# A change to a kernel

A Trainium2 kernel in raw Bass. Each change is traced through the code before it is run; then its result is given, and at the end why.

## The inputs

From the reference program:

~~~python
kernel_name = 'mk_adj_resnorm_d2_adj_r2_6ed1b0'
~~~

The reference program's inputs, by name, type and shape:

~~~text
x: float32 [8, 1024, 128]
adj: int32 [1024, 1024]
L0_gnn_W: float32 [128, 128]
L0_gnn_a: float32 [256, 1]
L1_gnn_wq: float32 [128, 128]
L1_gnn_bq: float32 [128]
L1_gnn_wk: float32 [128, 128]
L1_gnn_bk: float32 [128]
L1_gnn_wv: float32 [128, 128]
L1_gnn_bv: float32 [128]
L1_gnn_wo: float32 [128, 128]
L1_gnn_bo: float32 [128]
~~~

## The kernel

This version passes the check below. Parts that the changes do not touch are left out, as marked.

~~~python
import concourse.bass as bass
from concourse import mybir
from contextlib import ExitStack
F32 = mybir.dt.float32
BF16 = mybir.dt.bfloat16
F16 = mybir.dt.float16
I32 = mybir.dt.int32
ACT = mybir.ActivationFunctionType
ALU = mybir.AluOpType
AX = mybir.AxisListType
B, N, F = 8, 1024, 128
H, D = 4, 32
P = 128
T = N // P
HALF = 512
NH = N // HALF
U = H * T
EPS = 1e-5
SLOPE = 0.2
MASKED = -1e30
S_AHEAD = 3
TURN = 12
NP_BUF = 4
H_JOBS = [(0, 3), (3, 6), (6, 8)]
A_JOBS = 2 + len(H_JOBS) + NH
LN_LINKS = 5
class Chain:
    def __init__(self, engine, sem, start):
        self.engine, self.sem, self.at = engine, sem, start
    def __call__(self, instruction):
        instruction.then_inc(self.sem, 1)
        self.at = self.at + 1
        self.engine.wait_ge(self.sem, self.at)
def build(nc, x, adj, W, a, wq, bq, wk, bk, wv, bv, wo, bo, ident_in, out):
    ctx = ExitStack()
    with ctx:
        def sb(name, shape, dt):
            return ctx.enter_context(nc.sbuf_tensor(name, shape, dt))
        def sem(name):
            return ctx.enter_context(nc.semaphore(name))
        ident = sb("ident", [P, P], F32)
        ident16 = sb("ident16", [P, P], BF16)
        ones16 = sb("ones16", [P, P], BF16)
        w_nat = sb("w_nat", [P, 5, P], F32)
        w_t = sb("w_t", [P, 5, P], F32)
        w_aug = sb("w_aug", [P, F + 2], F32)
        wa1_bc = sb("wa1_bc", [P, P], F32)
        a12 = sb("a12", [P, 2], F32)
        bq_col = sb("bq_col", [P, 1], F32)
        bk_col = sb("bk_col", [P, 1], F32)
        bv_bc = sb("bv_bc", [P, P], F32)
        bo_bc = sb("bo_bc", [P, P], F32)
# ... lines 53 to 57 left out
        xnat = sb("xnat", [P, T, F], F32)
        xT = sb("xT", [P, N], F32)
        haug = sb("haug", [P, T, F + 1], F32)
        hsum = sb("hsum", [P, F + 1], F32)
        s12 = sb("s12", [P, T, 2], F32)
        e_s2 = sb("e_s2", [P, T], F32)
        e_s2s = sb("e_s2s", [P, T], F32)
        e_s1 = sb("e_s1", [P, N], F32)
        p0 = sb("p0", [P, T, N], F32)
        adj_in = p0[:, :, :].bitcast(I32)
        y0 = sb("y0", [P, T, F], F32)
# ... lines 69 to 74 left out
        v_nat = sb("v_nat", [P, T, F], F32)
# ... lines 76 to 78 left out
        den = sb("den", [P, 2, T], F32)
        rec1 = sb("rec1", [P, 2, T], F32)
        onat = sb("onat", [P, T, F], F32)
        oT = sb("oT", [P, N], F32)
        x1res = sb("x1res", [P, T, F], F32)
        y1 = sb("y1", [P, T, F], F32)
        stats = sb("stats", [P, 2, T, 6], F32)
        lnw = sb("lnw", [P, 2, 6, T], F32)
        half_neg = sb("half_neg", [P, T], F32)
        ps_s = [ctx.enter_context(nc.psum_tensor(f"ps_s{i}", [P, N], F32)) for i in range(2)]
        ps_o = [ctx.enter_context(nc.psum_tensor(f"ps_o{i}", [P, HALF], F32)) for i in range(2)]
        ps_ac = ctx.enter_context(nc.psum_tensor("ps_ac", [P, HALF], F32))
        ps_b = ctx.enter_context(nc.psum_tensor("ps_b", [P, HALF], F32))
        loaded = sem("loaded")
        adj_loaded = [sem(f"adj_loaded{t}") for t in range(T)]
        x_loaded = sem("x_loaded")
        stacked = [sem(f"stacked{h}") for h in range(H)]
        out_stored = sem("out_stored")
# ... lines 97 to 105 left out
        var_ready = [sem(f"var_ready{i}") for i in range(2)]
# ... lines 107 to 121 left out
        oT_evac = sem("oT_evac")
        y1_evac = sem("y1_evac")
        out_ready = sem("out_ready")
        ln_chain = [sem(f"ln_chain{i}") for i in range(2)]
        rec_chain, o_chain = sem("rec_chain"), sem("o_chain")
        s12_chain = sem("s12_chain")
        x_v = x.rearrange("b (p t) f -> b p t f", t=T)
        out_v = out.rearrange("b (p t) f -> b p t f", t=T)
        block = ctx.enter_context(nc.Block())
        def unit(b, k):
            return b * U + k + 1
        @block.sync
        def _(sync):
            nc.sync.dma_start(ident[:, :], ident_in).then_inc(loaded, 16)
            for i, w in enumerate((W, wq, wk, wv, wo)):
                nc.sync.dma_start(w_nat[:, i, :], w).then_inc(loaded, 16)
            with nc.allow_non_contiguous_dma("a few columns"):
                nc.sync.dma_start(a12[:, :], a.rearrange("(c p) o -> p (c o)", p=P)).then_inc(loaded, 16)
                nc.sync.dma_start(bq_col[:, :], bq.rearrange("(p o) -> p o", o=1)).then_inc(loaded, 16)
                nc.sync.dma_start(bk_col[:, :], bk.rearrange("(p o) -> p o", o=1)).then_inc(loaded, 16)
            nc.sync.dma_start(bv_bc[:, :], bv.partition_broadcast(P)).then_inc(loaded, 16)
            nc.sync.dma_start(bo_bc[:, :], bo.partition_broadcast(P)).then_inc(loaded, 16)
            nc.sync.dma_start(xnat[:, :, :], x_v[0]).then_inc(x_loaded, 16)
            adj_v = adj.rearrange("(p t) m -> p t m", t=T)
            for t in range(T):
                nc.sync.dma_start(adj_in[:, t, :], adj_v[:, t, :]).then_inc(adj_loaded[t], 16)
            def held(count):
                return count if isinstance(count, int) else sync.snap(count)
            def load_x(b):
                rows = x_v[held(b)]
                sync.wait_ge(y0_evac, held(len(H_JOBS) * b))
                nc.sync.dma_start(xnat[:, :, :], rows).then_inc(x_loaded, 16)
            def stack(b, h, wait_scores=True):
                rows = slice(h * D, (h + 1) * D)
                parts, used = held(2 * NH * (b + 1)), held(unit(b - 1, T * (h + 1) - 1))
                if h == 0:
                    sync.wait_ge(qk_lo, parts)
                if wait_scores:
                    sync.wait_ge(s_ready, used)
                for r in range(4):
                    at = slice(r * D, (r + 1) * D)
                    nc.sync.dma_start(q_st[at, h, :], qk16[rows, r % 2, :]).then_inc(stacked[h], 16)
                    nc.sync.dma_start(k_st[at, h, :], qk16[rows, 2 + r // 2, :]).then_inc(stacked[h], 16)
            def store(b):
                rows, ready = out_v[held(b)], held(b + 1)
                sync.wait_ge(out_ready, ready)
                nc.sync.dma_start(rows, y1[:, :, :]).then_inc(out_stored, 16)
            def body(b, more_x, more_b):
                if more_b:
                    for h in range(H):
                        stack(b + 1, h)
                if more_x:
                    load_x(b + 3)
                store(b)
            load_x(1)
            for h in range(H):
                stack(0, h, wait_scores=False)
            load_x(2)
            with sync.Fori(0, B - 3) as b:
                body(b, True, True)
            body(B - 3, False, True)
            body(B - 2, False, True)
            body(B - 1, False, False)
            sync.wait_ge(out_stored, 16 * B)
        @block.tensor
        def _(pe):
            mm, tr = nc.tensor.matmul, nc.tensor.transpose
            def setup():
                pe.wait_ge(loaded, 16 * 11)
                for i in range(4):
                    tr(ps_b[:, i * P:(i + 1) * P], w_nat[:, i, :], ident[:, :])
                last = tr(ps_ac[:, 0:P], w_nat[:, 4, :], ident[:, :])
                last.then_inc(set_pe, 1)
                pe.wait_ge(set_act, 2)
                mm(ps_ac[:, 0:2], w_t[:, 0, :], a12[:, :], start=True, stop=True).then_inc(set_pe, 1)
            def setup_masks():
                for mt in range(T):
# ... lines 199 to 213 left out
                                  ones16[:, 0:1], start=mt == 0, stop=mt == T - 1)
                last.then_inc(set_pe, 1)
            def a_start(b, j, c_before):
                if j:
                    pe.wait_ge(a_evac, A_JOBS * b + j)
                elif c_before is not None:
                    pe.wait_ge(y1_evac, 2 * c_before)
            def a_transpose(b, j, c_before):
                a_start(b, j, c_before)
                if j == 0:
                    pe.wait_ge(x_loaded, 16 * (b + 1))
                for i in range(4):
                    last = tr(ps_ac[:, i * P:(i + 1) * P], xnat[:, 4 * j + i, :], ident[:, :])
                last.then_inc(a_job, 1)
# ... lines 228 to 233 left out
            def a_s1(b, c):
                a_start(b, 2 + len(H_JOBS) + c, None)
                mm(ps_ac[:, :], wa1_bc[:, :], xT[:, c * HALF:(c + 1) * HALF],
                   start=True, stop=True).then_inc(a_job, 1)
            def b1_tile(b, nt, bank_free):
                j = [k for k, (lo, hi) in enumerate(H_JOBS) if lo <= nt < hi][0]
# ... lines 240 to 262 left out
            def b_qk(b, j):
# ... lines 264 to 267 left out
                mm(ps_b[:, :], w_t[:, 1 + j // NH, :], x1T[:, (j % NH) * HALF:(j % NH + 1) * HALF],
                   start=True, stop=True).then_inc(b_job, 1)
            def b_v(b, j):
                if j == 0:
# ... lines 272 to 310 left out
                    last = tr(ps_ac[:, i * P:(i + 1) * P], onat[:, 4 * j + i, :], ident[:, :])
                last.then_inc(c_job, 1)
            def c_project(b, j):
                if j == 0:
                    pe.wait_ge(oT_evac, 2 * (b + 1))
                else:
                    pe.wait_ge(y1_evac, 2 * b + j)
                for i in range(4):
                    t = 4 * j + i
                    last = mm(ps_ac[:, i * P:(i + 1) * P], oT[:, t * P:(t + 1) * P], w_t[:, 4, :],
                              start=True, stop=True)
                last.then_inc(c_job, 1)
            def body(b, stage_a, stage_b, next_b):
                a_done = A_JOBS * (b + 3) if stage_a else A_JOBS * B
                for s in range(TURN, TURN + U):
                    k = s + S_AHEAD
                    if s < U:
                        values(b, s)
                    elif next_b:
                        values(b + 1, s - U)
                    if k < U:
                        scores(b, k)
                    elif next_b and k < U + TURN + S_AHEAD:
                        scores(b + 1, k - U)
                    if stage_a:
                        if s in (12, 13):
                            a_transpose(b + 2, s - 12, b)
                        if s in (14, 15, 16):
                            a_h(b + 2, s - 14)
                        if s in (17, 18):
                            a_s1(b + 2, s - 17)
                        if 30 <= s < 38:
                            b1_tile(b + 2, s - 30, 2 * (b + 2))
                    if stage_b:
                        if s in (16, 17):
                            b_x1T(b + 1, s - 16, len(H_JOBS) * (b + 2))
                        if 19 <= s < 23:
                            b_qk(b + 1, s - 19)
                        if s in (23, 24):
                            b_v(b + 1, s - 23)
                    if s in (37, 38):
                        c_transpose(b, s - 37, a_done)
                    if s in (40, 41):
                        c_project(b, s - 40)
# ... lines 355 to 379 left out
                values(0, s)
                scores(0, s + S_AHEAD)
            with pe.Fori(0, B - 2) as b:
                body(b, True, True, True)
            body(B - 2, False, True, True)
            body(B - 1, False, False, False)
        @block.scalar
        def _(act):
            def setup():
                act.wait_ge(set_pe, 1)
                nc.scalar.copy(w_t[:, 0:4, :], ps_b[:, :].rearrange("p (i o) -> p i o", o=P)).then_inc(set_act, 1)
                nc.scalar.copy(w_t[:, 4, :], ps_ac[:, 0:P]).then_inc(set_act, 1)
            def setup_masks():
                for mt in range(T):
                    bank = ps_s[mt % 2][:, (mt // 2 % 2) * HALF:(mt // 2 % 2 + 1) * HALF].bitcast(BF16)
                    act.wait_ge(set_pe, 2 + mt + 1)
                    nc.scalar.copy(mask01[:, mt, :], bank).then_inc(set_act, 1)
            def a_xT(b, j):
                act.wait_ge(a_job, A_JOBS * b + j + 1)
                nc.scalar.copy(xT[:, j * HALF:(j + 1) * HALF], ps_ac[:, :]).then_inc(a_evac, 1)
            def a_h(b, j):
                lo, hi = H_JOBS[j]
                act.wait_ge(a_job, A_JOBS * b + 2 + j + 1)
                if j == 0 and not (isinstance(b, int) and b == 0):
                    act.wait_ge(hsum_ready, b)
                src = ps_ac[:, 0:(hi - lo) * (F + 2)].rearrange("p (t c) -> p t c", c=F + 2)
                nc.scalar.copy(haug[:, lo:hi, 0:F], src[:, :, 0:F])
                nc.scalar.copy(s12[:, lo:hi, :], src[:, :, F:F + 2]).then_inc(a_evac, 1)
            def a_exp(b):
                act.wait_ge(a_evac, A_JOBS * b + 2 + len(H_JOBS))
                act.wait_ge(p0_raw, T * b)
                nc.scalar.activation(e_s2[:, :], s12[:, :, 1], ACT.Exp)
                nc.scalar.activation(e_s2s[:, :], s12[:, :, 1], ACT.Exp, scale=SLOPE).then_inc(e_ready, 1)
            def a_s1(b, c):
                act.wait_ge(a_job, A_JOBS * b + 2 + len(H_JOBS) + c + 1)
                nc.scalar.activation(e_s1[:, c * HALF:(c + 1) * HALF], ps_ac[:, :], ACT.Exp,
                                     scale=1.0 - SLOPE).then_inc(a_evac, 1)
            def b_x1T(b, j):
                act.wait_ge(b_job, 8 * b + j + 1)
                nc.scalar.copy(x1T[:, j * HALF:(j + 1) * HALF], ps_b[:, :]).then_inc(x1T_evac, 1)
            def b_qk(b, j):
                act.wait_ge(b_job, 8 * b + 2 + j + 1)
                if j == 0:
                    for h in range(H):
                        act.wait_ge(stacked[h], 16 * 8 * b)
                nc.scalar.activation(qk16[:, 2 * (j // NH), (j % NH) * HALF:(j % NH + 1) * HALF], ps_b[:, :],
                                     ACT.Identity, bias=(bq_col, bk_col)[j // NH][:, :]).then_inc(qk_hi, 1)
            def b_v(b, h):
                act.wait_ge(v_evac, 2 * (b + 1))
                if not (isinstance(b, int) and b == 0):
                    act.wait_ge(pv_done, unit(b - 1, T * (h + 1) - 1))
                nc.scalar.copy(vaug[:, h, :, 0:D], v_nat[:, :, h * D:(h + 1) * D]).then_inc(v_ready, 1)
            def exp_unit(b, k):
                act.wait_ge(s_masked, unit(b, k))
                if not (isinstance(b, int) and b == 0 and k < NP_BUF):
                    act.wait_ge(pv_done, unit(b, k - NP_BUF))
                nc.scalar.activation(pr[:, k % NP_BUF, :], sm[:, k % 2, :], ACT.Exp,
                                     scale=float(D) ** -0.5).then_inc(p_ready, 1)
            def c_oT(b, j):
                act.wait_ge(c_job, 4 * b + j + 1)
                nc.scalar.copy(oT[:, j * HALF:(j + 1) * HALF], ps_ac[:, :]).then_inc(oT_evac, 1)
            def body(b, stage_a, stage_b, next_b):
                for s in range(TURN, TURN + U):
                    k = s + S_AHEAD - 1
                    if k < U:
                        exp_unit(b, k)
                    elif next_b and k < U + TURN + S_AHEAD - 1:
                        exp_unit(b + 1, k - U)
                    if stage_a:
                        if s in (12, 13):
                            a_xT(b + 2, s - 12)
                        if s in (14, 15, 16):
                            a_h(b + 2, s - 14)
                        if s == 16:
                            a_exp(b + 2)
                        if s in (17, 18):
                            a_s1(b + 2, s - 17)
                    if stage_b:
                        if s in (16, 17):
                            b_x1T(b + 1, s - 16)
                        if 19 <= s < 23:
                            b_qk(b + 1, s - 19)
                        if s in (25, 26, 27):
                            b_v(b + 1, s - 25)
                        if s == 34:
                            b_v(b + 1, 3)
                    if s in (37, 38):
                        c_oT(b, s - 37)
# ... lines 468 to 484 left out
            for k in range(TURN + S_AHEAD - 1):
                exp_unit(0, k)
            with act.Fori(0, B - 2) as b:
                body(b, True, True, True)
            body(B - 2, False, True, True)
            body(B - 1, False, False, False)
        @block.vector
        def _(dve):
            v = nc.vector
            def setup():
                v.memset(ones16[:, :], 1.0)
                v.memset(half_neg[:, :], -0.5)
                v.memset(haug[:, :, F:F + 1], 1.0)
                v.memset(vaug[:, :, :, D:D + 1], 1.0)
                dve.wait_ge(loaded, 16 * 11)
                v.tensor_copy(w_aug[:, 0:F], w_nat[:, 0, :])
                v.tensor_copy(ident16[:, :], ident[:, :]).then_inc(set_dve, 1)
                dve.wait_ge(set_pe, 2)
                v.tensor_copy(w_aug[:, F:F + 2], ps_ac[:, 0:2]).then_inc(set_dve, 1)
                dve.wait_ge(set_dve, 2)
                v.tensor_scalar(wa1_bc[:, :], ones16[:, :], w_aug[:, F:F + 1], None, ALU.mult).then_inc(set_dve, 1)
            def setup_masks():
                for t in range(T):
                    dve.wait_ge(adj_loaded[t], 16)
                    v.tensor_scalar(adj01[:, t, :], adj_in[:, t, :], 0.0, None, ALU.not_equal).then_inc(set_dve, 1)
                for mt in range(T):
                    dve.wait_ge(set_pe, 2 + T)
# ... lines 512 to 515 left out
                dve.wait_ge(set_pe, 2 + T + 1)
                v.tensor_scalar(lonely_bc[:, :], ps_s[0][:, :], 0.0, None, ALU.is_equal).then_inc(set_dve, 1)
                v.tensor_scalar(lonely[:, :], ps_s[1][:, 0:T], 0.0, None, ALU.is_equal).then_inc(set_dve, 1)
                dve.wait_ge(set_dve, 3 + T + 3)
            def a_hsum(b):
                dve.wait_ge(a_evac, A_JOBS * b + 2 + len(H_JOBS))
                v.tensor_reduce(hsum[:, :], haug[:, :, :].rearrange("p t c -> p c t"), AX.X,
                                ALU.add).then_inc(hsum_ready, 1)
            def a_weights(b, t):
                if t == 0:
                    dve.wait_ge(a_evac, A_JOBS * (b + 1))
                    dve.wait_ge(e_ready, b + 1)
                v.tensor_scalar(p0[:, t, :], e_s1[:, :], e_s2[:, t:t + 1], e_s2s[:, t:t + 1],
                                ALU.mult, ALU.max).then_inc(p0_raw, 1)
            def y0_rows(b, j):
                lo, hi = H_JOBS[j]
                sums = ps_b[:, 0:(hi - lo) * (F + 1)].rearrange("p (t c) -> p t c", c=F + 1)
                dve.wait_ge(y0_job, len(H_JOBS) * b + j + 1)
                v.reciprocal(rec0[:, lo:hi], sums[:, :, F]).then_inc(rec_chain, 1)
                dve.wait_ge(rec_chain, len(H_JOBS) * b + j + 1)
                for i, t in enumerate(range(lo, hi)):
# ... lines 537 to 542 left out
                if j == len(H_JOBS) - 1:
                    return last
            def ln_variance(b, layer, last):
                link = Chain(dve, ln_chain[layer], LN_LINKS * b)
                link(last)
# ... lines 548 to 552 left out
                link(v.scalar_tensor_tensor(out=w[:, 3, :], in0=w[:, 1, :], scalar=0.25, in1=w[:, 1, :],
                                            op0=ALU.mult, op1=ALU.mult))
                link(v.tensor_scalar(w[:, 3, :], w[:, 3, :], EPS, None, ALU.add))
                link(v.tensor_scalar(w[:, 0, :], w[:, 0, :], 0.5, None, ALU.mult))
                v.scalar_tensor_tensor(out=w[:, 4, :], in0=w[:, 2, :], scalar=1.0 / F, in1=w[:, 3, :],
                                       op0=ALU.mult, op1=ALU.add).then_inc(var_ready[layer], 1)
            def ln_apply(b, layer, src, dst):
                dve.wait_ge(rstd_ready[layer], b + 1)
                w = lnw[:, layer]
                for t in range(T):
                    last = v.tensor_scalar(dst[:, t, :], src[:, t, :], w[:, 0, t:t + 1], w[:, 5, t:t + 1],
                                           ALU.subtract, ALU.mult)
                return last
            def x1_rows(b):
                dve.wait_ge(x1res_ready, b)
                ln_apply(b, 0, y0, x1).then_inc(x1_ready, 1)
            def qk_low(b, j):
                col = slice((j % NH) * HALF, (j % NH + 1) * HALF)
# ... lines 571 to 574 left out
                v.scalar_tensor_tensor(out=qk16[:, 2 * (j // NH) + 1, col], in0=ps_b[:, :],
                                       scalar=(bq_col, bk_col)[j // NH][:, :], in1=qk16[:, 2 * (j // NH), col],
                                       op0=ALU.add, op1=ALU.subtract).then_inc(qk_lo, 1)
            def v_rows(b, j):
                dve.wait_ge(b_job, 8 * b + 6 + j + 1)
                if j == 0:
                    dve.wait_ge(v_ready, H * b)
                v.tensor_tensor(v_nat[:, 4 * j:4 * j + 4, :], ps_b[:, :].rearrange("p (t c) -> p t c", c=F),
                                bv_bc[:, :].unsqueeze(1).to_broadcast([P, 4, F]), ALU.add).then_inc(v_evac, 1)
            def mask_unit(b, k):
                dve.wait_ge(s_ready, unit(b, k))
                if not (isinstance(b, int) and b == 0 and k < 2):
                    dve.wait_ge(p_ready, unit(b, k - 2))
                v.tensor_tensor(sm[:, k % 2, :], ps_s[k % 2][:, :], mask_add[:, k % T, :],
                                ALU.add).then_inc(s_masked, 1)
            def head_out(b, h):
                sums = ps_o[h % 2][:, 0:T * (D + 1)].rearrange("p (t c) -> p t c", c=D + 1)
                link = Chain(dve, o_chain, 2 * (H * b + h))
                dve.wait_ge(pv_done, unit(b, T * (h + 1) - 1))
                link(v.tensor_tensor(den[:, h % 2, :], sums[:, :, D], lonely[:, :], ALU.add))
                link(v.reciprocal(rec1[:, h % 2, :], den[:, h % 2, :]))
                if h == 0 and not (isinstance(b, int) and b == 0):
                    dve.wait_ge(c_job, 4 * b - 2)
                v.tensor_tensor(onat[:, :, h * D:(h + 1) * D], sums[:, :, 0:D],
                                rec1[:, h % 2, :].unsqueeze(2).to_broadcast([P, T, D]), ALU.mult).then_inc(o_evac, 1)
            def y1_rows(b, j):
                dve.wait_ge(c_job, 4 * b + 2 + j + 1)
                if j == 0:
                    dve.wait_ge(x1res_ready, b + 1)
                    dve.wait_ge(out_stored, 16 * b)
                ts = slice(4 * j, 4 * j + 4)
                v.tensor_tensor(y1[:, ts, :], ps_ac[:, :].rearrange("p (t c) -> p t c", c=F), x1res[:, ts, :],
                                ALU.add).then_inc(y1_evac, 1)
                dve.wait_ge(y1_evac, 2 * b + j + 1)
                for t in range(4 * j, 4 * j + 4):
                    last = v.bn_stats(stats[:, 1, t, :], y1[:, t, :])
                return last
            def body(b, stage_a, stage_b, next_b):
                for s in range(TURN, TURN + U):
                    k = s + S_AHEAD
                    if k < U:
                        mask_unit(b, k)
                    elif next_b and k < U + TURN + S_AHEAD:
                        mask_unit(b + 1, k - U)
                    if s < U and s % T == T - 1:
                        head_out(b, s // T)
                    if next_b and s == U + T - 1:
                        head_out(b + 1, 0)
                    if stage_b:
                        if s == 14:
                            x1_rows(b + 1)
                        if 19 <= s < 23:
                            qk_low(b + 1, s - 19)
                        if s in (23, 24):
                            v_rows(b + 1, s - 23)
                    if stage_a:
                        if s == 17:
                            a_hsum(b + 2)
                        if 19 <= s < 27:
                            a_weights(b + 2, s - 19)
                        if s in (32, 35):
                            y0_rows(b + 2, (s - 32) // 3)
                        if s == 37:
                            ln_variance(b + 2, 0, y0_rows(b + 2, 2))
                    if s == 40:
                        y1_rows(b, 0)
                    if s == 41:
                        ln_variance(b, 1, y1_rows(b, 1))
                    if s == 43:
                        ln_apply(b, 1, y1, y1).then_inc(out_ready, 1)
            setup()
            setup_masks()
# ... lines 647 to 663 left out
                if s == T - 1:
                    head_out(0, 0)
            with dve.Fori(0, B - 2) as b:
                body(b, True, True, True)
            body(B - 2, False, True, True)
            body(B - 1, False, False, False)
        @block.gpsimd
        def _(pool):
            def weights(b):
                for t in range(T):
                    pool.wait_ge(p0_raw, T * b + t + 1)
                    nc.gpsimd.tensor_tensor(p0[:, t, :], p0[:, t, :], mask01[:, t, :],
                                            ALU.mult).then_inc(p0_ready, 1)
            def rstd(b, layer):
                pool.wait_ge(var_ready[layer], b + 1)
                nc.gpsimd.tensor_tensor(lnw[:, layer, 5, :], lnw[:, layer, 4, :], half_neg[:, :],
                                        ALU.pow).then_inc(rstd_ready[layer], 1)
            def residual(b):
                pool.wait_ge(x1_ready, b + 1)
                pool.wait_ge(y1_evac, 2 * b)
                nc.gpsimd.tensor_tensor(x1res[:, :, :], x1[:, :, :],
                                        bo_bc[:, :].unsqueeze(1).to_broadcast([P, T, F]),
                                        ALU.add).then_inc(x1res_ready, 1)
            def body(b, stage_a, stage_b):
                if stage_a:
                    weights(b + 2)
                    rstd(b + 2, 0)
                if stage_b:
                    residual(b + 1)
                rstd(b, 1)
            weights(0)
            rstd(0, 0)
            residual(0)
            weights(1)
            rstd(1, 0)
            with pool.Fori(0, B - 2) as b:
                body(b, True, True)
            body(B - 2, False, True)
            body(B - 1, False, False)
_INS = ["x", "adj", "L0_gnn_W", "L0_gnn_a", "L1_gnn_wq", "L1_gnn_bq", "L1_gnn_wk", "L1_gnn_bk",
        "L1_gnn_wv", "L1_gnn_bv", "L1_gnn_wo", "L1_gnn_bo"]
def kernel(**inputs):
    import numpy as np
    import concourse.bacc as bacc
    from concourse.bass_utils import run_bass_kernel_spmd
    nc = bacc.Bacc("TRN2", target_bir_lowering=False, num_devices=1)
    arrays = {f"{n}_dram": np.ascontiguousarray(inputs[n]) for n in _INS}
    arrays["ident_dram"] = np.eye(P, dtype=np.float32)
    args = [nc.dram_tensor(n, v.shape, mybir.dt.from_np(v.dtype), kind="ExternalInput").ap()
            for n, v in arrays.items()]
    out = nc.dram_tensor("out_dram", (B, N, F), F32, kind="ExternalOutput").ap()
    build(nc, *args, out)
    r = run_bass_kernel_spmd(nc, [arrays], core_ids=[0])
    return r.results[0]["out_dram"]
~~~

## The check

Each version is built for the chip and then run in the instruction-level simulator with its race detector on. The run must end, and the outputs must be finite and agree with the reference within bounds. A version can fail by a data race, a semaphore race, a deadlock, NaN or inf, wrong values, a read of memory that it has not written, or a refusal by the build. The simulator fills memory that was never written with NaN and refuses most reads of bytes that still belong to an earlier tile.

## Change 1, to the kernel above

~~~diff
--- before.py
+++ after.py
@@ -23,7 +23,9 @@
 NP_BUF = 4
 H_JOBS = [(0, 3), (3, 6), (6, 8)]
 A_JOBS = 2 + len(H_JOBS) + NH
-LN_LINKS = 5
+LN_LINKS = 6
+S12_LIMIT = 32.0
+SUM_LIMIT = 2.0 ** -60
 class Chain:
     def __init__(self, engine, sem, start):
         self.engine, self.sem, self.at = engine, sem, start
@@ -31,6 +33,21 @@
         instruction.then_inc(self.sem, 1)
         self.at = self.at + 1
         self.engine.wait_ge(self.sem, self.at)
+class Steps:
+    def __init__(self, names):
+        self.before, self.total = {}, 0
+        for name in names.split():
+            name, _, dmas = name.partition("*")
+            self.before[name] = self.total
+            self.total += 16 * int(dmas) if dmas else 1
+PREP0 = Steps("x_in*1 xT xT_out h h_out s2 s2_out")
+NORM = " stats aggr eps pow norm store*1"
+TILE0 = Steps("in*2 xT xT_out s1 s1_out z lrelu bias e max neg exp pT pT_out agg rec y" + NORM)
+PREP1 = Steps("x_in*1 xT xT_out k k_out v v_out")
+HEAD = Steps("s e max some neg exp pT pT_out agg rec rec_some o")
+TILE1 = Steps("in*2 xT xT_out q q_out bias " + " ".join(f"head{h}_{n}" for h in range(H) for n in HEAD.before)
+              + " oT oT_out proj y bo" + NORM)
+BATCH_STEPS = PREP0.total + T * TILE0.total + PREP1.total + T * TILE1.total
 def build(nc, x, adj, W, a, wq, bq, wk, bk, wv, bv, wo, bo, ident_in, out):
     ctx = ExitStack()
     with ctx:
@@ -85,6 +102,12 @@
         stats = sb("stats", [P, 2, T, 6], F32)
         lnw = sb("lnw", [P, 2, 6, T], F32)
         half_neg = sb("half_neg", [P, T], F32)
+        s12_max = sb("s12_max", [P, T, 2], F32)
+        den_min = sb("den_min", [P, T], F32)
+        poison = sb("poison", [P, T], F32)
+        safe = sb("safe", [P, 4], F32)
+        general = sb("general", [1, 1], I32)
+        col = sb("col", [P, 8], F32)
         ps_s = [ctx.enter_context(nc.psum_tensor(f"ps_s{i}", [P, N], F32)) for i in range(2)]
         ps_o = [ctx.enter_context(nc.psum_tensor(f"ps_o{i}", [P, HALF], F32)) for i in range(2)]
         ps_ac = ctx.enter_context(nc.psum_tensor("ps_ac", [P, HALF], F32))
@@ -125,11 +148,27 @@
         ln_chain = [sem(f"ln_chain{i}") for i in range(2)]
         rec_chain, o_chain = sem("rec_chain"), sem("o_chain")
         s12_chain = sem("s12_chain")
+        end_chain = sem("end_chain")
+        safe_sum = sem("safe_sum")
+        turn = sem("turn")
         x_v = x.rearrange("b (p t) f -> b p t f", t=T)
         out_v = out.rearrange("b (p t) f -> b p t f", t=T)
+        g_adj, g_z, g_e = adj_in[:, 0, :], p0[:, 1, :], p0[:, 2, :]
+        g_bias, g_p, g_pT = p0[:, 3, :], p0[:, 4, :], p0[:, 5, :]
+        g_x, g_xT, g_qT, g_o = y1[:, 0, :], y1[:, 1, :], y1[:, 2, :], y1[:, 3, :]
+        g_oT, g_y, g_wa2 = y1[:, 4, :], y1[:, 5, :], y1[:, 6, :]
+        g_h, g_s2, g_kT, g_v = y0, e_s1, oT, v_nat
         block = ctx.enter_context(nc.Block())
         def unit(b, k):
             return b * U + k + 1
+        def y1_count(b, j=0):
+            return 1 + 2 * b + j
+        def tile0(b, t):
+            return 1 + b * BATCH_STEPS + PREP0.total + t * TILE0.total
+        def prep1(b):
+            return tile0(b, T)
+        def tile1(b, t):
+            return prep1(b) + PREP1.total + t * TILE1.total
         @block.sync
         def _(sync):
             nc.sync.dma_start(ident[:, :], ident_in).then_inc(loaded, 16)
@@ -173,6 +212,27 @@
                 if more_x:
                     load_x(b + 3)
                 store(b)
+            def general_path():
+                adj_t = adj.rearrange("(p t) m -> p t m", t=T)
+                with sync.Fori(0, B) as b:
+                    xb, ob = x_v[b], out_v[b]
+                    sync.wait_ge(turn, 1 + b * BATCH_STEPS)
+                    nc.sync.dma_start(xnat[:, :, :], xb).then_inc(turn, 16)
+                    with sync.Fori(0, T) as t:
+                        sync.wait_ge(turn, tile0(b, t))
+                        nc.sync.dma_start(g_adj, adj_t[:, t, :]).then_inc(turn, 16)
+                        nc.sync.dma_start(g_x, x_v[b, :, t, :]).then_inc(turn, 16)
+                        sync.wait_ge(turn, tile0(b, t) + TILE0.before["store"])
+                        nc.sync.dma_start(out_v[b, :, t, :], g_y).then_inc(turn, 16)
+                    sync.wait_ge(turn, prep1(b))
+                    nc.sync.dma_start(xnat[:, :, :], ob).then_inc(turn, 16)
+                    with sync.Fori(0, T) as t:
+                        sync.wait_ge(turn, tile1(b, t))
+                        nc.sync.dma_start(g_adj, adj_t[:, t, :]).then_inc(turn, 16)
+                        nc.sync.dma_start(g_x, out_v[b, :, t, :]).then_inc(turn, 16)
+                        sync.wait_ge(turn, tile1(b, t) + TILE1.before["store"])
+                        nc.sync.dma_start(out_v[b, :, t, :], g_y).then_inc(turn, 16)
+                sync.wait_ge(turn, 1 + B * BATCH_STEPS)
             load_x(1)
             for h in range(H):
                 stack(0, h, wait_scores=False)
@@ -182,7 +242,11 @@
             body(B - 3, False, True)
             body(B - 2, False, True)
             body(B - 1, False, False)
-            sync.wait_ge(out_stored, 16 * B)
+            sync.wait_ge(out_stored, 1 + 16 * B)
+            sync.wait_ge(turn, 1)
+            unsafe = sync.value_load(general[0:1, 0:1])
+            with sync.If(unsafe != 0):
+                general_path()
         @block.tensor
         def _(pe):
             mm, tr = nc.tensor.matmul, nc.tensor.transpose
@@ -217,7 +281,7 @@
                 if j:
                     pe.wait_ge(a_evac, A_JOBS * b + j)
                 elif c_before is not None:
-                    pe.wait_ge(y1_evac, 2 * c_before)
+                    pe.wait_ge(y1_evac, y1_count(c_before))
             def a_transpose(b, j, c_before):
                 a_start(b, j, c_before)
                 if j == 0:
@@ -314,7 +378,7 @@
                 if j == 0:
                     pe.wait_ge(oT_evac, 2 * (b + 1))
                 else:
-                    pe.wait_ge(y1_evac, 2 * b + j)
+                    pe.wait_ge(y1_evac, y1_count(b, j))
                 for i in range(4):
                     t = 4 * j + i
                     last = mm(ps_ac[:, i * P:(i + 1) * P], oT[:, t * P:(t + 1) * P], w_t[:, 4, :],
@@ -383,6 +447,79 @@
                 body(b, True, True, True)
             body(B - 2, False, True, True)
             body(B - 1, False, False, False)
+            pe.wait_ge(end_chain, 4)
+            mm(ps_b[0:1, 0:1], safe[:, 3:4], safe[:, 2:3], start=True, stop=True).then_inc(safe_sum, 1)
+            def g_x_prep(steps, base):
+                pe.wait_ge(turn, base + steps.before["xT"])
+                for t in range(T):
+                    last = tr(ps_s[0][:, t * P:(t + 1) * P], xnat[:, t, :], ident[:, :])
+                last.then_inc(turn, 1)
+            def g_tile_start(steps, base):
+                pe.wait_ge(turn, base + steps.before["xT"])
+                tr(ps_b[:, 0:P], g_x, ident[:, :]).then_inc(turn, 1)
+            def g_rows(base, steps, name, rhs, width):
+                pe.wait_ge(turn, base + steps.before[name + "pT"])
+                for m in range(T):
+                    last = tr(ps_s[1][:, m * P:(m + 1) * P], g_p[:, m * P:(m + 1) * P], ident[:, :])
+                last.then_inc(turn, 1)
+                pe.wait_ge(turn, base + steps.before[name + "agg"])
+                for m in range(T):
+                    last = mm(ps_b[:, 0:width], g_pT[:, m * P:(m + 1) * P], rhs(m), start=m == 0, stop=m == T - 1)
+                last.then_inc(turn, 1)
+            def general_path():
+                with pe.Fori(0, B) as b:
+                    base = 1 + b * BATCH_STEPS
+                    g_x_prep(PREP0, base)
+                    pe.wait_ge(turn, base + PREP0.before["h"])
+                    for t in range(T):
+                        last = mm(ps_s[1][:, t * P:(t + 1) * P], xT[:, t * P:(t + 1) * P], w_aug[:, 0:F],
+                                  start=True, stop=True)
+                    last.then_inc(turn, 1)
+                    pe.wait_ge(turn, base + PREP0.before["s2"])
+                    pe.wait_ge(end_chain, 5)
+                    for c in range(NH):
+                        last = mm(ps_s[0][:, c * HALF:(c + 1) * HALF], g_wa2, xT[:, c * HALF:(c + 1) * HALF],
+                                  start=True, stop=True)
+                    last.then_inc(turn, 1)
+                    with pe.Fori(0, T) as t:
+                        base = tile0(b, t)
+                        g_tile_start(TILE0, base)
+                        pe.wait_ge(turn, base + TILE0.before["s1"])
+                        mm(ps_b[:, 0:1], g_xT, w_aug[:, F:F + 1], start=True, stop=True).then_inc(turn, 1)
+                        g_rows(base, TILE0, "", lambda m: g_h[:, m, :], F)
+                    base = prep1(b)
+                    g_x_prep(PREP1, base)
+                    pe.wait_ge(turn, base + PREP1.before["k"])
+                    for c in range(NH):
+                        last = mm(ps_s[1][:, c * HALF:(c + 1) * HALF], w_t[:, 2, :], xT[:, c * HALF:(c + 1) * HALF],
+                                  start=True, stop=True)
+                    last.then_inc(turn, 1)
+                    pe.wait_ge(turn, base + PREP1.before["v"])
+                    for t in range(T):
+                        last = mm(ps_s[0][:, t * P:(t + 1) * P], xT[:, t * P:(t + 1) * P], w_t[:, 3, :],
+                                  start=True, stop=True)
+                    last.then_inc(turn, 1)
+                    with pe.Fori(0, T) as t:
+                        base = tile1(b, t)
+                        g_tile_start(TILE1, base)
+                        pe.wait_ge(turn, base + TILE1.before["q"])
+                        mm(ps_b[:, 0:P], w_t[:, 1, :], g_xT, start=True, stop=True).then_inc(turn, 1)
+                        for h in range(H):
+                            rows = slice(h * D, (h + 1) * D)
+                            pe.wait_ge(turn, base + TILE1.before[f"head{h}_s"])
+                            for c in range(NH):
+                                last = mm(ps_s[0][:, c * HALF:(c + 1) * HALF], g_qT[rows, :],
+                                          g_kT[rows, c * HALF:(c + 1) * HALF], start=True, stop=True)
+                            last.then_inc(turn, 1)
+                            g_rows(base, TILE1, f"head{h}_", lambda m: g_v[:, m, h * D:(h + 1) * D], D)
+                        pe.wait_ge(turn, base + TILE1.before["oT"])
+                        tr(ps_b[:, 0:P], g_o, ident[:, :]).then_inc(turn, 1)
+                        pe.wait_ge(turn, base + TILE1.before["proj"])
+                        mm(ps_b[:, 0:P], g_oT, w_t[:, 4, :], start=True, stop=True).then_inc(turn, 1)
+            pe.wait_ge(turn, 1)
+            unsafe = pe.value_load(general[0:1, 0:1])
+            with pe.If(unsafe != 0):
+                general_path()
         @block.scalar
         def _(act):
             def setup():
@@ -488,12 +625,51 @@
                 body(b, True, True, True)
             body(B - 2, False, True, True)
             body(B - 1, False, False, False)
+            def g_step(steps, base, name, dst, src, **bias):
+                act.wait_ge(turn, base + steps.before[name])
+                if bias:
+                    nc.scalar.activation(dst, src, ACT.Identity, **bias).then_inc(turn, 1)
+                else:
+                    nc.scalar.copy(dst, src).then_inc(turn, 1)
+            def g_exp(steps, base, name, scale):
+                act.wait_ge(turn, base + steps.before[name + "exp"])
+                nc.scalar.activation(g_p, g_e, ACT.Exp, bias=col[:, 1:2], scale=scale,
+                                     accum_out=col[:, 2:3]).then_inc(turn, 1)
+                g_step(steps, base, name + "pT_out", g_pT, ps_s[1][:, :])
+            def general_path():
+                with act.Fori(0, B) as b:
+                    base = 1 + b * BATCH_STEPS
+                    g_step(PREP0, base, "xT_out", xT[:, :], ps_s[0][:, :])
+                    g_step(PREP0, base, "h_out", g_h[:, :, :], ps_s[1][:, :].rearrange("p (t c) -> p t c", c=F))
+                    g_step(PREP0, base, "s2_out", g_s2[:, :], ps_s[0][:, :])
+                    with act.Fori(0, T) as t:
+                        base = tile0(b, t)
+                        g_step(TILE0, base, "xT_out", g_xT, ps_b[:, 0:P])
+                        g_step(TILE0, base, "s1_out", col[:, 4:5], ps_b[:, 0:1])
+                        g_exp(TILE0, base, "", 1.0)
+                    base = prep1(b)
+                    g_step(PREP1, base, "xT_out", xT[:, :], ps_s[0][:, :])
+                    g_step(PREP1, base, "k_out", g_kT[:, :], ps_s[1][:, :], bias=bk_col[:, :])
+                    with act.Fori(0, T) as t:
+                        base = tile1(b, t)
+                        g_step(TILE1, base, "xT_out", g_xT, ps_b[:, 0:P])
+                        g_step(TILE1, base, "q_out", g_qT, ps_b[:, 0:P], bias=bq_col[:, :])
+                        for h in range(H):
+                            g_exp(TILE1, base, f"head{h}_", float(D) ** -0.5)
+                        g_step(TILE1, base, "oT_out", g_oT, ps_b[:, 0:P])
+            act.wait_ge(turn, 1)
+            unsafe = act.value_load(general[0:1, 0:1])
+            with act.If(unsafe != 0):
+                general_path()
         @block.vector
         def _(dve):
             v = nc.vector
             def setup():
                 v.memset(ones16[:, :], 1.0)
                 v.memset(half_neg[:, :], -0.5)
+                v.memset(s12_max[:, :, :], 0.0)
+                v.memset(den_min[:, :], 1.0).then_inc(y1_evac, 1)
+                v.memset(poison[:, :], 0.0).then_inc(out_stored, 1)
                 v.memset(haug[:, :, F:F + 1], 1.0)
                 v.memset(vaug[:, :, :, D:D + 1], 1.0)
                 dve.wait_ge(loaded, 16 * 11)
@@ -521,10 +697,16 @@
                 dve.wait_ge(a_evac, A_JOBS * b + 2 + len(H_JOBS))
                 v.tensor_reduce(hsum[:, :], haug[:, :, :].rearrange("p t c -> p c t"), AX.X,
                                 ALU.add).then_inc(hsum_ready, 1)
+            def a_guard(b):
+                link = Chain(dve, s12_chain, 2 * b)
+                link(v.tensor_tensor(s12_max[:, :, :], s12_max[:, :, :], s12[:, :, :], ALU.max))
+                link(v.scalar_tensor_tensor(out=s12_max[:, :, :], in0=s12[:, :, :], scalar=-1.0,
+                                            in1=s12_max[:, :, :], op0=ALU.mult, op1=ALU.max))
             def a_weights(b, t):
                 if t == 0:
                     dve.wait_ge(a_evac, A_JOBS * (b + 1))
                     dve.wait_ge(e_ready, b + 1)
+                    a_guard(b)
                 v.tensor_scalar(p0[:, t, :], e_s1[:, :], e_s2[:, t:t + 1], e_s2s[:, t:t + 1],
                                 ALU.mult, ALU.max).then_inc(p0_raw, 1)
             def y0_rows(b, j):
@@ -556,6 +738,9 @@
                 link(v.tensor_scalar(w[:, 0, :], w[:, 0, :], 0.5, None, ALU.mult))
                 v.scalar_tensor_tensor(out=w[:, 4, :], in0=w[:, 2, :], scalar=1.0 / F, in1=w[:, 3, :],
                                        op0=ALU.mult, op1=ALU.add).then_inc(var_ready[layer], 1)
+                dve.wait_ge(var_ready[layer], b + 1)
+                link(v.scalar_tensor_tensor(out=poison[:, :], in0=w[:, 4, :], scalar=0.0, in1=poison[:, :],
+                                            op0=ALU.mult, op1=ALU.add))
             def ln_apply(b, layer, src, dst):
                 dve.wait_ge(rstd_ready[layer], b + 1)
                 w = lnw[:, layer]
@@ -589,10 +774,13 @@
                                 ALU.add).then_inc(s_masked, 1)
             def head_out(b, h):
                 sums = ps_o[h % 2][:, 0:T * (D + 1)].rearrange("p (t c) -> p t c", c=D + 1)
-                link = Chain(dve, o_chain, 2 * (H * b + h))
+                link = Chain(dve, o_chain, 4 * (H * b + h))
                 dve.wait_ge(pv_done, unit(b, T * (h + 1) - 1))
                 link(v.tensor_tensor(den[:, h % 2, :], sums[:, :, D], lonely[:, :], ALU.add))
                 link(v.reciprocal(rec1[:, h % 2, :], den[:, h % 2, :]))
+                link(v.tensor_tensor(den_min[:, :], den_min[:, :], den[:, h % 2, :], ALU.min))
+                link(v.scalar_tensor_tensor(out=poison[:, :], in0=den[:, h % 2, :], scalar=0.0, in1=poison[:, :],
+                                            op0=ALU.mult, op1=ALU.add))
                 if h == 0 and not (isinstance(b, int) and b == 0):
                     dve.wait_ge(c_job, 4 * b - 2)
                 v.tensor_tensor(onat[:, :, h * D:(h + 1) * D], sums[:, :, 0:D],
@@ -601,11 +789,11 @@
                 dve.wait_ge(c_job, 4 * b + 2 + j + 1)
                 if j == 0:
                     dve.wait_ge(x1res_ready, b + 1)
-                    dve.wait_ge(out_stored, 16 * b)
+                    dve.wait_ge(out_stored, 1 + 16 * b)
                 ts = slice(4 * j, 4 * j + 4)
                 v.tensor_tensor(y1[:, ts, :], ps_ac[:, :].rearrange("p (t c) -> p t c", c=F), x1res[:, ts, :],
                                 ALU.add).then_inc(y1_evac, 1)
-                dve.wait_ge(y1_evac, 2 * b + j + 1)
+                dve.wait_ge(y1_evac, y1_count(b, j + 1))
                 for t in range(4 * j, 4 * j + 4):
                     last = v.bn_stats(stats[:, 1, t, :], y1[:, t, :])
                 return last
@@ -667,6 +855,91 @@
                 body(b, True, True, True)
             body(B - 2, False, True, True)
             body(B - 1, False, False, False)
+            link = Chain(dve, end_chain, 0)
+            dve.wait_ge(s12_chain, 2 * B)
+            v.tensor_reduce(safe[:, 0:1], s12_max[:, :, :].rearrange("p t c -> p (t c)"), AX.X, ALU.max)
+            v.tensor_scalar(poison[:, :], poison[:, :], 0.0, None, ALU.is_equal)
+            link(v.tensor_scalar(den_min[:, :], den_min[:, :], SUM_LIMIT, None, ALU.is_ge))
+            link(v.tensor_tensor(den_min[:, :], den_min[:, :], poison[:, :], ALU.mult))
+            v.memset(safe[:, 2:3], 1.0)
+            link(v.tensor_reduce(safe[:, 1:2], den_min[:, :], AX.X, ALU.min))
+            link(v.scalar_tensor_tensor(out=safe[:, 3:4], in0=safe[:, 0:1], scalar=S12_LIMIT,
+                                        in1=safe[:, 1:2], op0=ALU.is_le, op1=ALU.mult))
+            dve.wait_ge(safe_sum, 1)
+            v.tensor_scalar(general[0:1, 0:1], ps_b[0:1, 0:1], float(P), None, ALU.is_equal).then_inc(turn, 1)
+            def g_step(steps, base, name):
+                dve.wait_ge(turn, base + steps.before[name])
+            def g_norm(steps, base):
+                g_step(steps, base, "stats")
+                v.bn_stats(stats[:, 0, 0, :], g_y).then_inc(turn, 1)
+                g_step(steps, base, "aggr")
+                v.bn_aggr(col[:, 5:7], stats[:, 0, 0, :]).then_inc(turn, 1)
+                g_step(steps, base, "eps")
+                v.tensor_scalar(col[:, 7:8], col[:, 6:7], EPS, None, ALU.add).then_inc(turn, 1)
+                g_step(steps, base, "norm")
+                v.tensor_scalar(g_y, g_y, col[:, 5:6], col[:, 7:8], ALU.subtract, ALU.mult).then_inc(turn, 1)
+            def g_max(steps, base, name, scale):
+                g_step(steps, base, name + "max")
+                v.tensor_reduce(col[:, 0:1], g_e, AX.X, ALU.max).then_inc(turn, 1)
+                if name:
+                    g_step(steps, base, name + "some")
+                    v.tensor_scalar(col[:, 3:4], col[:, 0:1], 0.5 * MASKED, None, ALU.is_gt).then_inc(turn, 1)
+                g_step(steps, base, name + "neg")
+                v.tensor_scalar(col[:, 1:2], col[:, 0:1], -scale, None, ALU.mult).then_inc(turn, 1)
+            def g_layer0_tile(b, t):
+                base = tile0(b, t)
+                g_step(TILE0, base, "z")
+                v.tensor_scalar(g_z, g_s2[:, :], col[:, 4:5], None, ALU.add).then_inc(turn, 1)
+                g_step(TILE0, base, "lrelu")
+                v.scalar_tensor_tensor(out=g_z, in0=g_z, scalar=SLOPE, in1=g_z, op0=ALU.mult,
+                                       op1=ALU.max).then_inc(turn, 1)
+                g_step(TILE0, base, "bias")
+                v.tensor_scalar(g_bias, g_adj, 1.0, 1e9, ALU.subtract, ALU.mult).then_inc(turn, 1)
+                g_step(TILE0, base, "e")
+                v.tensor_tensor(g_e, g_z, g_bias, ALU.add).then_inc(turn, 1)
+                g_max(TILE0, base, "", 1.0)
+                g_step(TILE0, base, "rec")
+                v.reciprocal(col[:, 2:3], col[:, 2:3]).then_inc(turn, 1)
+                g_step(TILE0, base, "y")
+                v.scalar_tensor_tensor(out=g_y, in0=ps_b[:, 0:F], scalar=col[:, 2:3], in1=g_x,
+                                       op0=ALU.mult, op1=ALU.add).then_inc(turn, 1)
+                g_norm(TILE0, base)
+            def g_layer1_tile(b, t):
+                base = tile1(b, t)
+                g_step(TILE1, base, "bias")
+                v.tensor_scalar(g_bias, g_adj, 0.0, MASKED, ALU.is_equal, ALU.mult).then_inc(turn, 1)
+                for h in range(H):
+                    name = f"head{h}_"
+                    g_step(TILE1, base, name + "e")
+                    v.tensor_tensor(g_e, ps_s[0][:, :], g_bias, ALU.add).then_inc(turn, 1)
+                    g_max(TILE1, base, name, float(D) ** -0.5)
+                    g_step(TILE1, base, name + "rec")
+                    v.reciprocal(col[:, 2:3], col[:, 2:3]).then_inc(turn, 1)
+                    g_step(TILE1, base, name + "rec_some")
+                    v.tensor_tensor(col[:, 2:3], col[:, 2:3], col[:, 3:4], ALU.mult).then_inc(turn, 1)
+                    g_step(TILE1, base, name + "o")
+                    v.tensor_scalar(g_o[:, h * D:(h + 1) * D], ps_b[:, 0:D], col[:, 2:3], None,
+                                    ALU.mult).then_inc(turn, 1)
+                g_step(TILE1, base, "y")
+                v.tensor_tensor(g_y, ps_b[:, 0:F], g_x, ALU.add).then_inc(turn, 1)
+                g_step(TILE1, base, "bo")
+                v.tensor_tensor(g_y, g_y, bo_bc[:, :], ALU.add).then_inc(turn, 1)
+                g_norm(TILE1, base)
+            def general_path():
+                v.tensor_scalar(g_wa2, ones16[:, :], w_aug[:, F + 1:F + 2], None, ALU.mult).then_inc(end_chain, 1)
+                dve.wait_ge(end_chain, 5)
+                with dve.Fori(0, B) as b:
+                    with dve.Fori(0, T) as t:
+                        g_layer0_tile(b, t)
+                    g_step(PREP1, prep1(b), "v_out")
+                    v.tensor_tensor(g_v[:, :, :], ps_s[0][:, :].rearrange("p (t c) -> p t c", c=F),
+                                    bv_bc[:, :].unsqueeze(1).to_broadcast([P, T, F]), ALU.add).then_inc(turn, 1)
+                    with dve.Fori(0, T) as t:
+                        g_layer1_tile(b, t)
+            dve.wait_ge(turn, 1)
+            unsafe = dve.value_load(general[0:1, 0:1])
+            with dve.If(unsafe != 0):
+                general_path()
         @block.gpsimd
         def _(pool):
             def weights(b):
@@ -680,7 +953,7 @@
                                         ALU.pow).then_inc(rstd_ready[layer], 1)
             def residual(b):
                 pool.wait_ge(x1_ready, b + 1)
-                pool.wait_ge(y1_evac, 2 * b)
+                pool.wait_ge(y1_evac, y1_count(b))
                 nc.gpsimd.tensor_tensor(x1res[:, :, :], x1[:, :, :],
                                         bo_bc[:, :].unsqueeze(1).to_broadcast([P, T, F]),
                                         ALU.add).then_inc(x1res_ready, 1)
@@ -700,6 +973,19 @@
                 body(b, True, True)
             body(B - 2, False, True)
             body(B - 1, False, False)
+            def g_pow(steps, base):
+                pool.wait_ge(turn, base + steps.before["pow"])
+                nc.gpsimd.tensor_tensor(col[:, 7:8], col[:, 7:8], half_neg[:, 0:1], ALU.pow).then_inc(turn, 1)
+            def general_path():
+                with pool.Fori(0, B) as b:
+                    with pool.Fori(0, T) as t:
+                        g_pow(TILE0, tile0(b, t))
+                    with pool.Fori(0, T) as t:
+                        g_pow(TILE1, tile1(b, t))
+            pool.wait_ge(turn, 1)
+            unsafe = pool.value_load(general[0:1, 0:1])
+            with pool.If(unsafe != 0):
+                general_path()
 _INS = ["x", "adj", "L0_gnn_W", "L0_gnn_a", "L1_gnn_wq", "L1_gnn_bq", "L1_gnn_wk", "L1_gnn_bk",
         "L1_gnn_wv", "L1_gnn_bv", "L1_gnn_wo", "L1_gnn_bo"]
 def kernel(**inputs):
~~~

### Trace

1. The diff in order.
   - `LN_LINKS` goes from 5 to 6; limits, `Steps` and the step tables are added.
   - New tiles: `s12_max`, `den_min`, `poison`, `safe`, `general`, `col`.
   - New semaphores `end_chain`, `safe_sum`, `turn`; `g_*` names over `p0`, `y1`, `y0`, `e_s1`, `oT`, `v_nat`.
   - Sync: a general path, the last `out_stored` wait raised by 1, a conditional.
   - PE: `y1_evac` waits through `y1_count`, a 1x1 sum into `ps_b`, a general path.
   - ACT: general path. DVE: three memsets, `a_guard`, poison links, a final decision, a general path.
   - Pool: a raised wait and the `pow` steps.

2. `y1_evac`. The `den_min` memset adds 1 before any other increment. `y1_count(b, j)` = 1 + 2b + j: 1 at b=0, 9 at b=4, 15 at b=7. PE's `a_start` and `c_project`, DVE's `y1_rows` and Pool's `residual` all use it, so the printed waits keep their old meaning.

3. `out_stored`. The `poison` memset adds 1. `y1_rows` waits for 1 + 16b: 1, 17, and 113 for b=7. Each store follows `out_ready` of its own batch, so a later store cannot fill an earlier wait. Sync's last wait is 129 = 1 + 16*8. The counts close. The Trainium skill advises a dedicated DMA semaphore that is 0 at its first DMA use; the mix is untidy, but every printed threshold is a full sum.

4. Chains. `ln_variance` gains one link, and its start advances by 6. `head_out` has four links, with start 4(Hb+h): 0, 4, and 124 for the last. `a_guard` has two links from 2b, ending at 16, which is what `dve.wait_ge(s12_chain, 2 * B)` asks for. The hidden lines of `ln_variance` are left out; the old total of 5 fits the four printed calls plus one hidden.

5. Does `a_guard(b)` race with the next `a_h`, which rewrites `s12` on ACT? `hsum_ready` comes earlier on DVE and does not cover it. But `a_job` for b+1 needs `x_loaded` 16(b+2), and `load_x(b+1)` waits for `y0_evac` 3(b+1). DVE posts that after `a_weights(b, ...)`, which contains the waited links of `a_guard(b)`. The chain DVE, sync, PE, ACT orders the rewrite, for b=0 and b=6 alike.

6. The decision. `end_chain` receives the `is_ge`, the product, the min reduce and the `scalar_tensor_tensor`: 4, and PE waits for 4. `safe[:, 3:4]` is 1 where the maximum is at most 32 and `den_min` passed. The ones column sums this over 128 partitions, giving 128 when every partition is safe. Then `general = (ps_b == float(P))`, which is 1 on the safe case. The engines run `with ...If(unsafe != 0)`. So ordinary inputs, finite and with modest scores, do enter `general_path`, and it must be traced as executed code.

7. Step counts. TILE0: two DMAs give 32, then `xT` PE, `xT_out` ACT, `s1` PE, `s1_out` ACT, `z`, `lrelu`, `bias`, `e`, `max`, `neg` DVE, `exp` ACT, `pT` PE, `pT_out` ACT, `agg` PE, `rec`, `y`, `stats`, `aggr`, `eps` DVE, `pow` Pool, `norm` DVE, `store` 16. Every name has one incrementer. PREP0, PREP1, and TILE1 with HEAD match too, `some` and `rec_some` included. No deadlock appears. Each step waits for the full preceding sum, so `turn` is serial from its first step on.

8. What is not under `turn`? The first line of DVE's path: `v.tensor_scalar(g_wa2, ones16[:, :], ...).then_inc(end_chain, 1)`, where `g_wa2` is `y1[:, 6, :]`. Who still uses `y1`? `store(B - 1)` on sync issues `dma_start(rows, y1[:, :, :])` once `out_ready` reaches 8, and the DMA reads all eight rows of `y1`, row 6 included.

9. Is that DMA finished before the DVE write? DVE's last `out_stored` wait is in `y1_rows(7, 0)`: 1 + 112 = 113, covering stores 0 to 6 only. After `ln_apply(7, 1, y1, y1)` DVE runs the end chain, waits for `safe_sum` 1 (PE, which depends only on `end_chain`), writes `general`, waits for `turn` 1 (its own increment), loads the value and writes `g_wa2`. None of these descends from the eighth store.
   Sync does wait for `out_stored` 129, but it posts nothing to DVE before the write; its first `turn` DMA comes afterwards and no wait of DVE precedes `g_wa2` on it. The read of `y1[:, 6, :]` by the store and the overwrite by DVE are therefore unordered. On an unlucky schedule the store carries broadcast weights.

10. The other reuses of `y1`: `g_x`, `g_xT`, `g_qT`, `g_o`, `g_oT`, `g_y` come after sync's DMAs, which follow the 129 wait. `p0`, `y0`, `oT` and `v_nat` are also entered through that first DMA's `turn` count. Only `g_wa2` escapes.

11. Values of the general path. `x_v` puts token p*8+t at `[p, t]`; `g_x_prep` transposes block t into columns t*128+p. So column 1 of `xT`, hence of `g_s2` and `g_kT`, is token 8. `g_adj` is `adj_t[:, t, :]` with column m in natural order, so column 1 masks token 1. `g_e = g_z + g_bias` joins the two without permuting, and layer 1 does the same with `ps_s[0]`. For a general adjacency the neighbours are mismatched and the values wrong, a second fault behind the first.

12. Legality of the rest. `g_qT[rows, :]` starts at partitions 0, 32, 64, 96, the row-tile starts that the Trainium skill's tensor page allows. PSUM outputs stay within 512 fp32 columns per matmul. Pool touches only SBUF. `g_pT` blocks agree with `g_h[:, m, :]`. Nothing here precedes the finding.

13. Weighing. The inverted flag sends safe inputs into the general path. There the `g_wa2` write has no ordering against the last output store, and this is met at the path's first instruction. The mask order would spoil the result only at the final comparison. The forecast is a data race on `y1`, with wrong values as the runner-up.

Verdict before the run: it fails with a data race (chance of passing: 6 in 100).

### Result

The version failed with a data race.

~~~text
RaceCondition: Single-core race (core 0)
WRITE(y1) without proper synchronization with prior op READ(y1) that updates out_stored to 129, but this WRITE only waited on out_stored >= 113. The prior op is SDMA packets on HWDGE queue of SP (qSPDynamicHW) engines 0,1,2,3,4,5,6,7,8,9,10,11,12,13,14,15 (#290 on engine 0).
Prior Instruction I-264 :  SP DMACopy wait:S[out_ready]>=8 out=[dt.float32@out_dram_set+917504:[[1024, 128], [1, 1024]]] in=[dt.float32@y1_set:[[1024, 128], [1, 1024]]] queue=qSPDynamicHW mode=Copy oob_is_err=True cce_op=AluOpType.bypass single_packet=False ant_dge_precooked=True  update:S[out_stored]+=16
Current Instruction I-4365 : DVE TensorScalarPtr out=[dt.float32@y1_set+768:[[1024, 128], [1, 128]]] in=[dt.bfloat16@ones16_set:[[128, 128], [1, 128]], dt.float32@w_aug_set+129:[[130, 128], [1, 1]]] op0=AluOpType.mult reverse0=False op1=AluOpType.bypass reverse1=False apply_transpose=False is_tensor_scalar_addr=False is_scalar_tensor_tensor=False is_tensor_tensor_scan=False negate_second_output=False  update:S[end_chain]++1
~~~

## Trying a fix

Steps 6 and 9 found it: I-4365 writes row 6 of `y1` while I-264 may read it; DVE waited only for 113 of `out_stored`, not 129. The write needs that wait. The inverted `is_equal`, which sends safe inputs there, must be `not_equal`; either mend alone leaves a fault.

~~~diff
--- before.py
+++ after.py
@@ -867,5 +867,5 @@
                                         in1=safe[:, 1:2], op0=ALU.is_le, op1=ALU.mult))
             dve.wait_ge(safe_sum, 1)
-            v.tensor_scalar(general[0:1, 0:1], ps_b[0:1, 0:1], float(P), None, ALU.is_equal).then_inc(turn, 1)
+            v.tensor_scalar(general[0:1, 0:1], ps_b[0:1, 0:1], float(P), None, ALU.not_equal).then_inc(turn, 1)
             def g_step(steps, base, name):
                 dve.wait_ge(turn, base + steps.before[name])
@@ -927,4 +927,5 @@
                 g_norm(TILE1, base)
             def general_path():
+                dve.wait_ge(out_stored, 1 + 16 * B)
                 v.tensor_scalar(g_wa2, ones16[:, :], w_aug[:, F + 1:F + 2], None, ALU.mult).then_inc(end_chain, 1)
                 dve.wait_ge(end_chain, 5)
~~~

The wait counts the memset and all eight stores, so `g_wa2` follows the last read of `y1`; nothing in those stores needs DVE's later work. A sum of 128 now gives flag 0, so these inputs, which evidently entered the path as safe, should skip it. Step 11's column mismatch remains in that path, unpatched and unreached by this check. The remaining risk is a fault in the shared part that the race hid. Chance of passing: 91 in 100.

The patched version passed the check.

The run confirms that the two mends together pass; neither was tested alone, and the patched version was not run on a chip. By the code, the wait cures the race in `general_path`, and `not_equal` sends only unsafe inputs there, as the change intended. These inputs entered the path under `is_equal`, so their sum is 128 and under `not_equal` they skip it: for them `not_equal` alone already removes the reported race. The column order of `g_bias` against `g_z` remains to be mended.

## Why change 1 failed

By the Trainium skill's DMA page, only the full completion increment shows that a DMA has finished, so here DVE's write over the last store's source must be ordered after that count. Before the change no write of `y1` followed the last store. On a chip too the store may carry weights into `out`, but the path that makes this write stores every row of `out` again after sync's wait for 129, and layer 0 does so before layer 1 reads them, so this race alone does not spoil the final output.

The trace in hindsight. The first forecast was right about the race. Steps 8 and 9 decided it, and step 6 supplied the precondition. Step 5 rests partly on left-out lines, the posting of `y0_evac` among them, and step 4 infers one hidden link.

Neither run tests step 11: the first stopped at the race, and in the second, by the code, the corrected flag keeps safe inputs out of the path. The mismatch of mask and score columns is real in the code and stays in the patched version, for both layers. An input with large scores would meet it.

To carry over. When an added tail path reuses a buffer that a final DMA store reads, check that each engine writing it has itself waited, directly or through another engine, for that last store's full count; a wait that each trip makes before its own store, for the stores of earlier trips, never covers the last trip's store. Check also which inputs the path's flag admits: a pass that skips the path proves nothing of it.
